# A change to a kernel

A Trainium2 kernel in raw Bass. Each change is traced through the code before it is run; then its result is given, and at the end why.

## The kernel

This version passes the check below. Parts that the changes do not touch are left out, as marked.

~~~python
from contextlib import ExitStack
import numpy as np
import concourse.bass as bass
from concourse import mybir
F32, BF16, I32, U32 = mybir.dt.float32, mybir.dt.bfloat16, mybir.dt.int32, mybir.dt.uint32
ALU = mybir.AluOpType
ACT = mybir.ActivationFunctionType
AX = mybir.AxisListType
P = 128
N, C, EDGES = 3125, 256, 53125
TILES = -(-N // P)
LAST = N - (TILES - 1) * P
PAIRS = -(-EDGES // (2 * P))
ITEMS = PAIRS + TILES - 1
# ... lines 15 to 17 left out
GB = PAIRS // 2
# ... lines 19 to 21 left out
HID = 1024
EXPERTS = 8
# ... lines 24 to 28 left out
        self.eng, self.sem, self.base, self.local, self.per, self.start, self.turns = eng, sem, 0, 0, None, 0, 0
# ... lines 30 to 47 left out
def apart(ph, eng):
    eng.sem_inc(ph.passes, 1)
def ready(t, slots=2):
    return t + slots + 1
def free(t):
    return t + 1
def sweep(eng, n, step):
    with eng.Fori(0, n // 2) as i:
# ... lines 56 to 59 left out
def staggered(eng, n, steps, order=None):
# ... lines 61 to 69 left out
    with eng.Fori(0, (n - depth) // 2) as i:
# ... lines 71 to 74 left out
        turn(done, r, n - done)
def ringed(eng, n, ring, steps):
    assert n % ring == 0
    depth = len(steps) - 1
    steps = [s if s else (lambda t, r, i: None) for s in steps]
    def turn(base, i, r, limit):
        for j, step in enumerate(steps):
            d = r + depth - j
            if d >= 0 and d < limit:
                step(base + d, d % ring, i + d // ring)
    for r in range(-depth, 0):
        turn(0, 0, r, n)
    with eng.Fori(0, n // ring - 1) as i:
        for r in range(ring):
            turn(i * ring, i, r, n)
    for r in range(ring):
        turn(n - ring, n // ring - 1, r, ring)
class Kit:
# ... lines 93 to 99 stand in the diff
        self.iota_row = sb("iota_row", [P, 256], F32)
        self.iota_p = sb("iota_p", [P, 1], F32)
        self.x = sb("x", [P, TILES, C], F32)
        self.h = sb("h", [P, TILES, TABW], F32)
        self.acc = sb("acc", [P, TILES, ACCW], F32)
        self.item_tile = sb("item_tile", [1, ITEMS + 8], I32)
        self.src_of = sb("src_of", [P, SUBP], I32)
        self.dst_in = sb("dst_in", [P, SUBP], F32)
        self.src_hi = sb("src_hi", [P, SUBP], F32)
        self.is_last = sb("is_last", [P, SUBP], F32)
        self.dst_rows = dram("dst_rows", [SUBP, P], BF16)
        self.src_rows = dram("src_rows", [SUBP, P], BF16)
        self.key_rows = dram("key_rows", [SUBP + 1, P], F32)
        self.off_rows = dram("off_rows", [SUBP, P], F32)
        self.kv_table = dram("kv_table", [TILES * P, 512], F32)
        self.h_table = dram("h_table", [TILES * P, TABW], F32)
        self.h_table3 = dram("h_table3", [TILES * P, 257], F32)
        self.routed_in = dram("routed_in", [SLOTS_X * P, C], F32)
        self.routed_out = dram("routed_out", [SLOTS_X * P, C], F32)
    def sb(self, name, shape, dt):
        return self.ctx.enter_context(self.nc.sbuf_tensor(name, shape, dt))
    def dram(self, name, shape, dt):
        return self.nc.dram_tensor(name, shape, dt, kind="Internal").ap()
class Phase:
    def __init__(self, k, name):
        self.k, self.name, self.ctx, self.sems = k, name, ExitStack(), []
# ... lines 126 to 128 left out
    def __exit__(self, *a):
        self.ctx.__exit__(*a)
        self.k.nc.clear_and_free_semaphores(self.sems)
        self.k.nc.all_engine_barrier()
    def sem(self, name):
        self.sems.append(self.k.nc.alloc_semaphore(name=f"{self.name}_{name}"))
        return self.sems[-1]
    def sb(self, name, shape, dt=F32):
        return self.ctx.enter_context(self.k.nc.sbuf_tensor(f"{self.name}_{name}", shape, dt))
    def block(self):
        return self.ctx.enter_context(self.k.nc.Block())
def wide(row):
    return row.rearrange("(a c) -> a c", a=1).to_broadcast([P, row.shape[0]])
def phase_constants(k, rstd, shift):
    nc = k.nc
    with Phase(k, "const") as ph:
        cleared, base, link = ph.sem("cleared"), ph.sem("base"), ph.sem("link")
# ... lines 146 to 149 left out
        def _(pool):
            nc.gpsimd.memset(k.x[:, TILES - 1, :], 0.0).then_inc(cleared, 1)
            nc.gpsimd.iota(k.iota_row[:], pattern=[[1, 256]], base=0, channel_multiplier=0,
# ... lines 153 to 156 left out
        def _(dve):
# ... lines 158 to 161 left out
            v.tensor_scalar(k.ident[:], k.iota_row[:, 0:P], k.iota_p[:, 0:1], None, ALU.is_equal)
            v.tensor_scalar(k.before[:], k.iota_row[:, 0:P], k.iota_p[:, 0:1], None, ALU.is_gt)
# ... lines 164 to 171 left out
        def _(sp):
# ... lines 173 to 176 left out
            sp.wait_ge(cleared, 1)
            sp.dma_start(k.x[0:LAST, TILES - 1, :], k.ins["x"][(TILES - 1) * P:N, :]).then_inc(loaded[-1], 16)
            sp.wait_ge(loaded[-1], 32)
def phase_items(k):
    nc = k.nc
    tail = EDGES - (PAIRS - 1) * 2 * P
    with Phase(k, "items") as ph:
# ... lines 184 to 231 left out
        def _(pe):
            pe.wait_ge(fed, 1)
            for b in range(2):
                mm = nc.tensor.matmul(k.ps[0][0:TILES - 1, 0:1], passed[0:GB, b, :], k.ones[0:GB, 0:1],
                                      start=(b == 0), stop=(b == 1))
            mm.then_inc(made, 1)
            pe.wait_ge(fed, 2)
            nc.tensor.matmul(k.ps[1][:, 0:ITEMS], k.ones[0:TILES - 1, :], stepped[0:TILES - 1, :], start=True, stop=True)
            for b, (k0, m) in enumerate(kb):
                mm = nc.tensor.matmul(k.ps[2 + b][0:m, 0:1], stepped[0:TILES - 1, k0:k0 + m], k.ones[0:TILES - 1, 0:1],
                                      start=True, stop=True)
            mm.then_inc(made, 1)
            pe.wait_ge(fed, 3)
            for a, arr in enumerate((dst, src)):
                for s in range(2):
                    for b in range(2):
                        mm = nc.tensor.matmul(k.ps[4 + 2 * a + s][:, 0:ITEMS], arr[0:GB, b, s * P:(s + 1) * P],
                                              sel[0:GB, b, :], start=(b == 0), stop=(b == 1))
            mm.then_inc(made, 1)
            pe.wait_ge(fed, 4)
            for a, arr in enumerate((dst, src)):
                for q, (k0, m) in enumerate(kb):
                    for b in range(2):
                        mm = nc.tensor.matmul(k.ps[[0, 1][a]][0:m, q * 256:q * 256 + 256], sel[0:GB, b, k0:k0 + m],
                                              arr[0:GB, b, :], start=(b == 0), stop=(b == 1))
            mm.then_inc(made, 1)
        @block.vector
        def _(dve):
# ... lines 260 to 269 left out
            for b in range(2):
                last = v.tensor_scalar(passed[:, b, :], lim[:], dst[:, b, 255:256], None, ALU.is_gt)
# ... lines 272 to 356 left out
def phase_dense(k, name, kb, outs, stage, per_stage, evac, per_evac, loads=(), sb=(), stores=(), exps=None, evac_act=None, ahead=None):
    nc = k.nc
    with Phase(k, name) as ph:
        ph.buf = {n: ph.sb(n, shape, dt) for n, shape, dt in sb}
# ... lines 361 to 366 left out
        ph.capped, ph.exped, ph.summed, ph.divided = (ph.sem(s) for s in ("capped", "exped", "summed", "divided"))
# ... lines 368 to 372 left out
        def _(sp):
            for dst, src in loads:
                sp.dma_start(ph.buf[dst][:] if isinstance(dst, str) else dst, src).then_inc(loaded, 16)
            for last, dst, src in stores:
                sp.wait_ge(taken, ready(last))
                if evac_act:
                    sp.wait_ge(act_taken, ready(last))
# ... lines 380 to 385 left out
        def _(dve):
# ... lines 387 to 392 left out
            def stage_step(t, slot):
                dve.wait_ge(turned, free(t))
# ... lines 395 to 397 left out
            def evac_step(t, slot):
                dve.wait_ge(made, ready(t))
# ... lines 400 to 409 left out
        def _(act):
            act.sem_inc(copied, 2)
            def copy_step(t, slot):
                act.wait_ge(turned, ready(t))
                act.wait_ge(made, free(t))
                nc.scalar.copy(turned_tile[:, slot, :], pst[slot][:, 0:kb * P]).then_inc(copied, 1)
            def exp_step(t, slot):
                act.wait_ge(ph.capped, t + 1)
                act.activation(ph.buf[exps][:, slot, :], ph.buf[exps][:, slot, :], ACT.Exp).then_inc(ph.exped, 1)
            def evac_step(t, slot):
                act.wait_ge(made, ready(t))
# ... lines 421 to 425 left out
        def _(pe):
# ... lines 427 to 430 left out
            def turn_step(t, slot):
                pe.wait_ge(staged, ready(t))
                pe.wait_ge(copied, free(t))
                for b in range(kb):
                    mm = nc.tensor.transpose(pst[slot][:, b * P:(b + 1) * P], staged_tile[:, slot, b * P:(b + 1) * P],
                                             k.ident[:])
                mm.then_inc(turned, 1)
            def product_step(t, slot):
                pe.wait_ge(copied, ready(t))
                pe.wait_ge(taken, free(t))
                if evac_act:
                    pe.wait_ge(act_taken, free(t))
                for j, (w, width) in enumerate(outs):
                    wt = ph.buf[w] if isinstance(w, str) else w
                    for b in range(kb):
                        mm = nc.tensor.matmul(pso[slot][j][:, 0:width], turned_tile[:, slot, b * P:(b + 1) * P],
                                              wt[:, b, 0:width], start=(b == 0), stop=(b == kb - 1))
                mm.then_inc(made, 1)
# ... lines 449 to 456 left out
def row(buf, t, a, b):
    return buf[:, bass.ds(t, 1), a:b].rearrange("p a c -> p (a c)")
# ... lines 459 to 471 left out
        sb=[("wq", [P, 2, C], F32), ("wkv", [P, 2, 2 * C], F32), ("bq", [P, C], F32), ("bkv", [P, 2 * C], F32)],
# ... lines 473 to 475 left out
def load_batches(sp, used, credits, tables, row_in, between=lambda: None):
    def load(b, slot):
        for table, tile in tables:
            sp.dma_start(tile[:, slot, :], item_rows(table, 4 * b, 4)).then_inc(row_in[slot], 16)
# ... lines 480 to 483 left out
        for slot in range(2):
            sp.wait_ge(used, i * 8 + (4 * slot + 4 + credits))
            load(2 * i + (2 + slot), slot)
def phase_attention_edges(k):
    nc = k.nc
    RING = 8
    S = 4
    W = C + HEADS0
    with Phase(k, "edges0") as ph:
        rows = ph.sb("rows", [P, RING, 2, 2 * C])
        index = ph.sb("index", [P, RING, 2], I32)
# ... lines 495 to 497 left out
        hot = ph.sb("hot", [P, S, 2 * P])
# ... lines 499 to 504 left out
        cleared, consts, indexed = ph.sem("cleared"), ph.sem("consts"), ph.sem("indexed")
        gathered = [ph.sem(f"gathered{r}") for r in range(RING)]
        row_in = [ph.sem(f"row_in{s}") for s in range(2)]
        hot_t_made, q_made, multiplied, reduced, clipped, exped, hot_made, weighted, summed, added = (
# ... lines 509 to 523 left out
        def _(pool):
            def gather(t, r, i):
                pool.wait_ge(indexed, t + 1)
                apart(ph, pool)
                for s in range(2):
                    nc.gpsimd.indirect_dma_start(rows[:, r, s, :], None, k.kv_table,
                                                 bass.IndirectOffsetOnAxis(ap=index[:, r, s:s + 1], axis=0)
                                                 ).then_inc(gathered[r], 16)
                if isinstance(t, int) and t == 1:
                    nc.gpsimd.memset(k.acc[:, :, 0:W], 0.0).then_inc(cleared, 1)
# ... lines 534 to 539 left out
        def _(act):
# ... lines 541 to 543 left out
            def one_hot_t(t, r, i):
                act.wait_ge(row_in[r // 4], (i + 1) * 16)
                act.wait_ge(q_made, free(t))
# ... lines 547 to 551 left out
            def exps(t, r, i):
                act.wait_ge(clipped, ready(t, S))
                act.wait_ge(summed, free(t))
                act.activation(out_rows[:, r % S, :, C:W], score[:, r % S, :].rearrange("p (s h) -> p s h", s=2),
                               ACT.Exp).then_inc(exped, 1)
            def one_hot(t, r, i):
                for s in range(2):
                    last = act.activation(hot[:, r % S, s * P:(s + 1) * P], k.iota_row[:, 0:P], ACT.Abs,
                                          bias=k.dst_in[:, bass.ds(2 * t + s, 1)], scale=-1.0)
                last.then_inc(link_h, 1)
# ... lines 562 to 571 left out
        def _(pe):
            pe.sem_inc(q_made, S)
            pe.sem_inc(summed, S)
            def q_of_edges(t, r, i):
                n = pe.value_load(k.item_tile[0:1, bass.ds(t, 1)], min_val=0, max_val=TILES - 1)
                pe.wait_ge(hot_t_made, ready(t, S))
                pe.wait_ge(multiplied, free(t))
                for s in range(2):
                    mm = nc.tensor.matmul(psq[r % S][:, s * C:(s + 1) * C], hot_t[:, r % S, s * P:(s + 1) * P],
                                          row(k.h, n, 0, C), start=True, stop=True)
                mm.then_inc(q_made, 1)
            def sums(t, r, i):
                pe.wait_ge(weighted, ready(t, S))
                pe.wait_ge(exped, ready(t, S))
                pe.wait_ge(hot_made, ready(t, S))
                pe.wait_ge(added, free(t))
                for s in range(2):
                    mm = nc.tensor.matmul(pso[r % S][:, 0:W], hot[:, r % S, s * P:(s + 1) * P], out_rows[:, r % S, s, :],
                                          start=(s == 0), stop=(s == 1))
                mm.then_inc(summed, 1)
            ringed(pe, ITEMS, RING, [q_of_edges, None, None, None, None, sums])
        @block.vector
        def _(dve):
# ... lines 595 to 597 left out
            v.tensor_scalar(minus_p[:], k.iota_p[:], -1.0, None, ALU.mult).then_inc(consts, 1)
            for s in (multiplied, reduced, clipped, weighted, added):
                dve.sem_inc(s, S)
            def stage_index(t, r):
                v.tensor_copy(index[:, r, :], k.src_of[:, bass.ds(2 * t, 2)]).then_inc(indexed, 1)
            def multiply(t, r, i):
                dve.wait_ge(gathered[r], (i + 1) * 32)
                dve.wait_ge(q_made, ready(t, S))
                dve.wait_ge(reduced, t + S - 1)
                v.tensor_tensor(prod[:, r % 2, :], psq[r % S][:, 0:2 * C], rows[:, r, :, 0:C], ALU.mult).then_inc(multiplied, 1)
            def reduce(t, r, i):
                dve.wait_ge(multiplied, ready(t, S))
                dve.wait_ge(exped, free(t))
                v.tensor_reduce(score[:, r % S, :], prod[:, r % 2, :].rearrange("p (g d) -> p g d", d=HD0), AX.X, ALU.add
                                ).then_inc(reduced, 1)
            def clip(t, r, i):
                dve.wait_ge(reduced, ready(t, S))
                v.tensor_scalar(score[:, r % S, :], score[:, r % S, :], 10.0, -10.0, ALU.min, ALU.max).then_inc(clipped, 1)
            def weigh(t, r, i):
                dve.wait_ge(summed, free(t))
                dve.wait_ge(exped, ready(t, S))
                e = out_rows[:, r % S, :, C:W].rearrange("p s (h o) -> p s h o", o=1).to_broadcast([P, 2, HEADS0, HD0])
                v.tensor_tensor(out_rows[:, r % S, :, 0:C].rearrange("p s (h d) -> p s h d", d=HD0),
                                rows[:, r, :, C:2 * C].rearrange("p s (h d) -> p s h d", d=HD0), e, ALU.mult
                                ).then_inc(weighted, 1)
            def add(t, r, i):
                n = dve.value_load(k.item_tile[0:1, bass.ds(t, 1)], min_val=0, max_val=TILES - 1)
                dve.wait_ge(weighted, ready(t, S))
                stage_index(t + RING, r)
                dve.wait_ge(summed, ready(t, S))
                dve.wait_ge(cleared, 1)
                dve.wait_ge(added, t + S)
                v.tensor_tensor(row(k.acc, n, 0, W), row(k.acc, n, 0, W), pso[r % S][:, 0:W], ALU.add
                                ).then_inc(added, 1)
# ... lines 632 to 659 left out
        self.rows, self.turned = ph.sb("rows", [P, 2, C]), ph.sb("turned", [P, 2, 2, P])
# ... lines 661 to 666 left out
def ffn_tensor(k, f, pe, n, wait_rows, wait_up, wait_down, multi):
# ... lines 668 to 672 left out
    def turn(t, slot):
        wait_rows(pe, t, slot)
        pe.wait_ge(f.copies, free(t))
        for b in range(2):
            mm = nc.tensor.transpose(pst[slot][:, b * P:(b + 1) * P], f.rows[:, slot, b:C:2], k.ident[:])
        mm.then_inc(f.turns, 1)
    def up(t, slot):
        wait_up(pe, t, slot)
        pe.wait_ge(f.copies, ready(t))
        pe.wait_ge(f.gelus, free(t))
        w = slot if multi else 0
        for j in range(HID // P):
            for b in range(2):
                mm = nc.tensor.matmul(psh[slot][j // 4][:, (j % 4) * P:(j % 4 + 1) * P], f.w1[:, w, b, j:HID:HID // P],
                                      f.turned[:, slot, b, :], start=(b == 0), stop=(b == 1))
        mm.then_inc(f.ups, 1)
    def down(t, slot):
        wait_down(pe, t, slot)
        pe.wait_ge(f.gelus, ready(t))
        pe.wait_ge(f.taken, free(t))
        w = slot if multi else 0
        for j in range(HID // P):
            mm = nc.tensor.matmul(pso[slot][:, 0:C], f.hidden[:, slot, j, :], f.w2[:, w, j, :],
                                  start=(j == 0), stop=(j == HID // P - 1))
        mm.then_inc(f.downs, 1)
    staggered(pe, n, [turn, up, down])
def turned_copy(k, f, dve, wait_up, multi, affine):
    v = k.nc.vector
    dve.sem_inc(f.copies, 2)
    def copy(t, slot):
        w = slot if multi else 0
        wait_up(dve, t, slot)
        dve.wait_ge(f.turns, ready(t))
        dve.wait_ge(f.ups, free(t))
        ps = k.ps[slot]
        if affine:
            for b in range(2):
                last = v.tensor_scalar(f.turned[:, slot, b, :], ps[:, b * P:(b + 1) * P], f.g[:, w, b:b + 1],
                                       f.b[:, w, b:b + 1], ALU.mult, ALU.add)
        else:
            last = v.tensor_copy(f.turned[:, slot, :, :], ps[:, 0:2 * P].rearrange("p (b n) -> p b n", b=2))
        last.then_inc(f.copies, 1)
    return copy
def ffn_scalar(k, f, act, n, wait_up, multi):
    act.sem_inc(f.gelus, 2)
    def gelu(t, slot):
        w = slot if multi else 0
        wait_up(act, t, slot)
        act.wait_ge(f.ups, ready(t))
        act.wait_ge(f.downs, free(t))
        for j in range(HID // P):
            last = act.activation(f.hidden[:, slot, j, :], k.ps[2 + 2 * slot + j // 4][:, (j % 4) * P:(j % 4 + 1) * P],
                                  ACT.Gelu, bias=f.b1[:, w, j:j + 1])
        last.then_inc(f.gelus, 1)
    act.activation(f.warm[:], k.ones[:, 0:1], ACT.Gelu)
    sweep(act, n, gelu)
def phase_node_ffn(k, rstd, shift):
    nc, a = k.nc, k.ins
    with Phase(k, "ffn0") as ph:
# ... lines 732 to 746 left out
        def _(pe):
            pe.wait_ge(f.weights_in, 16 * len(loads))
            ffn_tensor(k, f, pe, TILES, lambda e, t, s: e.wait_ge(f.rows_ready, ready(t)),
# ... lines 750 to 755 left out
        def _(dve):
# ... lines 757 to 761 left out
            def stage(t, slot):
                dve.wait_ge(f.turns, free(t))
                v.tensor_scalar(f.rows[:, slot, :], row(k.h, t, 0, C), rstd[:, bass.ds(t, 1)], shift[:, bass.ds(t, 1)],
                                ALU.mult, ALU.add).then_inc(f.rows_ready, 1)
            def take(t, slot):
                c.at(t)
                c(v.tensor_tensor(part[:, slot, :], row(k.h, t, 0, C), f.b2[:, 0, :], ALU.add))
                dve.wait_ge(f.downs, ready(t))
                c(v.tensor_tensor(part[:, slot, :], part[:, slot, :], k.ps[6 + slot][:, 0:C], ALU.add))
                v.tensor_tensor(row(k.x, t, 0, C), row(k.x, t, 0, C), part[:, slot, :], ALU.add).then_inc(f.taken, 1)
            staggered(dve, TILES, [stage, turned_copy(k, f, dve, lambda e, t, s: None, False, True), None, take])
class Route:
    def __init__(self, k, ctx, name):
        def sb(n, shape, dt):
            return ctx.enter_context(k.nc.sbuf_tensor(f"{name}_{n}", shape, dt))
# ... lines 777 to 780 left out
def phase_gate(k, name, r, wg, bg, rstd, shift):
    nc = k.nc
    def stage(ph, t, slot, dst, c):
        for d in (row(k.h, t, 0, C), dst):
            last = nc.vector.tensor_scalar(d, row(k.x, t, 0, C), rstd[:, bass.ds(t, 1)], shift[:, bass.ds(t, 1)],
# ... lines 786 to 792 left out
def phase_route(k, name, r):
    nc = k.nc
    TE = TILES * EXPERTS
    with Phase(k, name) as ph:
        hot = ph.sb("hot", [P, 2, TILES, EXPERTS])
        mx = ph.sb("mx", [P, TILES, EXPERTS])
        ix = ph.sb("ix", [P, TILES, EXPERTS], U32)
        which = ph.sb("which", [P, TILES, 2])
# ... lines 801 to 882 left out
def phase_experts(k, name, r, prefix, norm):
# ... lines 884 to 887 left out
    with Phase(k, name) as ph:
# ... lines 889 to 900 left out
        def _(sp):
            def expert(t):
                return sp.value_load(r.expert[0:1, bass.ds(t, 1)], min_val=0, max_val=EXPERTS - 1)
            def load_rows(t, slot):
                sp.wait_ge(f.turns, free(t))
                sp.dma_start(f.rows[:, slot, :], k.routed_in[bass.ds(t * P, P), :]).then_inc(f.rows_in[slot], 16)
            def load_up(t, slot):
                n, s = expert(t), f.up_in[slot]
                sp.wait_ge(f.gelus, free(t))
                sp.dma_start(f.w1[:, slot], w["W1"][bass.ds(n, 1)].rearrange("a (p b) n -> p (a b) n", b=2)).then_inc(s, 16)
                sp.dma_start(f.b1[:, slot, :], w["b1"][bass.ds(n, 1)].rearrange("a (p j) -> p (a j)", p=P)).then_inc(s, 16)
                if norm:
                    for tile, n_ in ((f.g, "ln_g"), (f.b, "ln_b")):
                        sp.dma_start(tile[:, slot, :], w[n_][bass.ds(n, 1)].rearrange("a (p b) -> p (a b)", b=2)).then_inc(s, 16)
            def load_down(t, slot):
                n, s = expert(t), f.down_in[slot]
                sp.wait_ge(f.taken, free(t))
                sp.dma_start(f.w2[:, slot], w["W2"][bass.ds(n, 1)].rearrange("a (p j) n -> p (a j) n", p=P)).then_inc(s, 16)
                sp.dma_start(f.b2[:, slot, :], w["b2"][bass.ds(n, 1)].to_broadcast([P, C])).then_inc(s, 16)
# ... lines 920 to 927 left out
        def _(dve):
            dve.sem_inc(f.taken, 2)
            def take(t, slot):
                down_there(dve, t, slot)
                dve.wait_ge(f.downs, ready(t))
                dve.wait_ge(drained, free(t))
# ... lines 934 to 936 left out
        def _(pool):
            pool.sem_inc(drained, 2)
            def store(t, slot):
                pool.wait_ge(f.taken, ready(t))
                pool.dma_start(k.routed_out[bass.ds(t * P, P), :], result[:, slot, :]).then_inc(stored, 16)
# ... lines 942 to 944 left out
def phase_combine(k, name, r, rstd, shift, last):
    nc = k.nc
    RING = 8
    with Phase(k, name) as ph:
        got = ph.sb("got", [P, RING, C])
        gathered = [ph.sem(f"gathered{i}") for i in range(RING)]
        added, link, stored = ph.sem("added"), ph.sem("link"), ph.sem("stored")
# ... lines 952 to 955 left out
        def _(pool):
            for i, (t, j) in enumerate(steps):
                m_ = P if t < TILES - 1 else LAST
                if i >= RING:
                    pool.wait_ge(added, i - RING + 1)
                nc.gpsimd.indirect_dma_start(got[0:m_, i % RING, :], None, k.routed_out,
                                             bass.IndirectOffsetOnAxis(ap=r.place[0:m_, t, j:j + 1], axis=0)
                                             ).then_inc(gathered[i % RING], 16)
        @block.vector
        def _(dve):
            v, c = nc.vector, Chain(dve, link)
            for i, (t, j) in enumerate(steps):
                m_ = P if t < TILES - 1 else LAST
                dve.wait_ge(gathered[i % RING], 16 * (i // RING + 1))
                if i:
                    dve.wait_ge(added, i)
                v.scalar_tensor_tensor(k.x[0:m_, t, :], got[0:m_, i % RING, :], r.share[0:m_, t, j:j + 1], k.x[0:m_, t, :],
                                       ALU.mult, ALU.add).then_inc(added, 1)
                if m and t % 5 == 4 and j == 1:
                    dve.wait_ge(added, i + 1)
# ... lines 976 to 983 left out
        def _(sp):
            if last:
                for g in range(TILES // 5):
                    n = 5 if g < TILES // 5 - 1 else 4
                    sp.wait_ge(added, 2 * (5 * g + n))
                    sp.dma_start(k.out[5 * g * P:(5 * g + n) * P, :].rearrange("(t p) c -> p t c", p=P),
                                 k.x[:, 5 * g:5 * g + n, :]).then_inc(stored, 16)
                sp.wait_ge(added, 2 * TILES)
# ... lines 992 to 1000 left out
class Spans:
    def __init__(self, k, ctx):
        def sb(n, shape):
            return ctx.enter_context(k.nc.sbuf_tensor(f"span_{n}", shape, BF16))
# ... lines 1005 to 1012 left out
def phase_spans(k, s, layers):
# ... lines 1014 to 1023 left out
    with Phase(k, "spans") as ph:
# ... lines 1025 to 1048 left out
        def _(dve):
            v, c = nc.vector, Chain(dve, link)
            dve.wait_ge(loaded, 16 * (2 + BLK + 8))
            def penalty(dst, flag):
                c(v.tensor_scalar(dst, flag, 1.0, BIG, ALU.subtract, ALU.mult))
            c(v.memset(same[:, :, 0:1], 0.0))
            c(v.tensor_tensor(same[:, :, 1:P], key[:, :, 1:P], key[:, :, 0:P - 1], ALU.is_equal))
            penalty(s.prev[:], same[:])
            c(v.tensor_tensor(same[:, :, 0:P - 1], key[:, :, 1:P], key[:, :, 0:P - 1], ALU.is_equal))
            c(v.memset(same[:, :, P - 1:P], 0.0))
            penalty(s.next[:], same[:])
            c(v.tensor_tensor(same[:, :, P - 1], key[:, :, P - 1], first_next[:], ALU.is_equal))
            c(v.tensor_scalar(same[:], same[:], -1.0, 1.0, ALU.mult, ALU.add))
            c(v.tensor_scalar(low[:], off[:], 0.0, None, ALU.is_ge))
            c(v.tensor_scalar(off[:], off[:], float(P), None, ALU.is_lt))
            c(v.tensor_tensor(low[:], low[:], off[:], ALU.mult))
            penalty(s.in_item[:], low[:])
            c(v.tensor_tensor(same[:], same[:], low[:], ALU.mult))
            dve.sem_inc(flagged, 1)
            for b in range(BLK):
                c(v.tensor_scalar(off[:, b, :], key[:, b, :], key[:, b, 0:1], None, ALU.is_equal))
                c(v.tensor_scalar(low[:, b, :], key[:, b, :], key[:, b, P - 1:P], None, ALU.is_equal))
            penalty(s.head[:], off[:])
            penalty(s.tail[:], low[:])
            c(v.tensor_tensor(s.carry[:, 1:SUBP + 1], first[:, 1:SUBP + 1], last_[:, 0:SUBP], ALU.is_equal))
# ... lines 1074 to 1076 left out
            c(v.tensor_tensor(first[:], first[:], last_[:], ALU.is_equal))
# ... lines 1078 to 1082 left out
            dve.wait_ge(w_loaded, 48 * len(parts))
            for w, (vec, _), wa, wt, av in parts:
                heads, width = vec.shape
                for b in range(wt.shape[1]):
                    for i in range(2):
                        p = prod[:, 0, 0:heads * width]
                        c(v.tensor_tensor(p, wt[:, b, :], av[:, i, :], ALU.mult))
                        c(v.tensor_reduce(wa[:, b, i * heads:(i + 1) * heads], p.rearrange("p (h d) -> p h d", d=width), AX.X, ALU.add))
        @block.tensor
        def _(pe):
            pe.wait_ge(flagged, 1)
            for b in range(BLK):
                mm = nc.tensor.transpose(k.ps[0][:, b * P:(b + 1) * P], same[:, b, :], k.ident[:])
            mm.then_inc(turned, 1)
class Gat:
    def __init__(self, buf, n, heads, width, table):
        self.n, self.H, self.D, self.table = n, heads, width, table
        self.W = heads * (width + 1)
# ... lines 1101 to 1108 stand in the diff
    @staticmethod
    def buffers(k, ctx, heads):
        shapes = {"of_node": [P, 2 * heads, TILES], "of_src": [P, heads, SUBP], "shared": [P, max(2 * heads * SUBP, 8 * ACCW)],
                  "last_max": [P, SUBS, heads + 1], "own": [P, heads, TILES], "inv": [P, heads, TILES]}
        return {n: ctx.enter_context(k.nc.sbuf_tensor(f"gat_{n}", s, F32)) for n, s in shapes.items()}
def phase_gat_dense(k, g, kb, w, wa, ahead, stage, sb, loads):
    nc = k.nc
    H, D = g.H, g.D
    def node(t):
        return k.h[:, bass.ds(t, 1), 0:g.W].rearrange("p a (h d) -> p (a h) d", d=D + 1)
    def evac(ph, t, slot, ps, c):
        v = nc.vector
        apart(ph, c.eng)
        v.tensor_copy(node(t)[:, :, D], k.ones[:, 0:H])
        return v.tensor_copy(g.of_node[:, :, bass.ds(t, 1)].rearrange("p h a -> p (h a)"), ps[1][:, 0:2 * H])
    def evac_act(t, ps):
        return nc.scalar.copy(node(t)[:, :, 0:D], ps[0][:, 0:H * D].rearrange("p (h d) -> p h d", d=D))
    phase_dense(k, f"gat{g.n}", kb, [("w", H * D), (wa, 2 * H)], stage, 0, evac, 0,
                sb=sb + [("w", [P, kb, H * D], F32)], loads=loads + [("w", weights(w))],
                exps="neg" if ahead else None, evac_act=evac_act, ahead=ahead,
                stores=tile_stores(g.table, k.h, g.W))
def phase_gat_scores(k, g):
    nc, H = k.nc, g.H
    RING = 8
    HT = H * TILES
    with Phase(k, f"gat{g.n}_scores") as ph:
        rows = ph.sb("rows", [P, 2, 2, 4 * 256], BF16)
        hot = ph.sb("hot", [P, 4, 2, 256], BF16)
# ... lines 1137 to 1147 left out
        def _(sp):
            load_batches(sp, hots, 4, [(k.src_rows, rows[:, 0]), (k.dst_rows, rows[:, 1])], row_in)
        @block.gpsimd
        def _(pool):
            pool.sem_inc(chosen, 4)
            pool.wait_ge(cut, 1)
            def choose(t, r, i):
                n = pool.value_load(k.item_tile[0:1, bass.ds(t, 1)], min_val=0, max_val=TILES - 1)
                pool.wait_ge(made, free(t))
                apart(ph, pool)
                nc.gpsimd.tensor_copy(of_item[:, r % 4, :, :],
                                      parts[:].rearrange("p c (h t) -> p c h t", t=TILES)[:, :, :, bass.ds(n, 1)]
                                      .rearrange("p c h a -> p c (h a)")).then_inc(chosen, 1)
            ringed(pool, ITEMS, RING, [choose])
        @block.tensor
        def _(pe):
            pe.sem_inc(made, 4)
            pe.wait_ge(cut, 1)
            def products(t, r, i):
                slot = r % 4
                pe.wait_ge(hots, ready(t, 4))
                pe.wait_ge(chosen, ready(t, 4))
                pe.wait_ge(masked, free(t))
                pe.wait_ge(dst_taken, free(t))
                for s in range(2):
                    for p in range(3):
                        nc.tensor.matmul(bank[slot][:, s * HT:(s + 1) * HT], hot[:, slot, 0, s * P:(s + 1) * P],
                                         parts[:, p, 0:HT], start=(p == 0), stop=(p == 2))
                for s in range(2):
                    for p in range(3):
                        mm = nc.tensor.matmul(dst_bank[slot][:, s * 2 * H:(s + 1) * 2 * H],
                                              hot[:, slot, 1, s * P:(s + 1) * P],
                                              of_item[:, slot, p, :], start=(p == 0), stop=(p == 2))
                mm.then_inc(made, 1)
            ringed(pe, ITEMS, RING, [products])
        @block.scalar
        def _(act):
            act.sem_inc(dst_taken, 4)
            def take(t, r, i):
                act.wait_ge(made, ready(t, 4))
                act.copy(g.of_dst[:, :, bass.ds(2 * t, 2)],
                         dst_bank[r % 4][:, 0:4 * H].rearrange("p (s h) -> p h s", s=2)).then_inc(dst_taken, 1)
            ringed(act, ITEMS, RING, [take])
        @block.vector
        def _(dve):
# ... lines 1193 to 1196 left out
            v.memset(g.of_src[:, :, SUBS:SUBP], 0.0)
# ... lines 1198 to 1204 left out
            def one_hots(t, r, i):
                dve.wait_ge(row_in[r // 4], (i + 1) * 32)
                dve.wait_ge(made, free(t))
                if r % 4 == 0:
                    v.tensor_tensor(tile_hot[:, r // 4], k.iota_row[:, 0:TILES].rearrange("p (a n) -> p a n", a=1).to_broadcast([P, 8, TILES]),
                                    k.src_hi[:, bass.ds(2 * t, 8)].rearrange("p (s a) -> p s a", a=1).to_broadcast([P, 8, TILES]),
                                    ALU.is_equal)
                v.tensor_scalar(hot[:, r % 4, :, :], rows[:, :, r // 4, r % 4 * 256:(r % 4 + 1) * 256], k.iota_p[:, 0:1], None,
                                ALU.is_equal).then_inc(hots, 1)
            def mask(t, r, i):
                dve.wait_ge(hots, ready(t, 4))
                dve.wait_ge(made, ready(t, 4))
                dve.wait_ge(picks, free(t))
                v.tensor_tensor(picked[:, r % 2], bank[r % 4][:, 0:2 * HT].rearrange("p (s h n) -> p s h n", s=2, h=H),
                                tile_hot[:, r // 4, r % 4 * 2:r % 4 * 2 + 2].rearrange("p s (a n) -> p s a n", a=1).to_broadcast([P, 2, H, TILES]), ALU.mult
                                ).then_inc(masked, 1)
            def pick(t, r, i):
                dve.wait_ge(masked, ready(t, 4))
                v.tensor_reduce(g.of_src[:, :, bass.ds(2 * t, 2)].rearrange("p h s -> p s h"), picked[:, r % 2], AX.X, ALU.add
                                ).then_inc(picks, 1)
            ringed(dve, ITEMS, RING, [one_hots, None, mask, pick])
def phase_gat_softmax(k, g, s):
    nc, H = k.nc, g.H
    with Phase(k, f"gat{g.n}_softmax") as ph:
# ... lines 1229 to 1237 left out
        def _(pe):
            for h in range(H):
                for b in range(BLK):
                    mm = nc.tensor.transpose(k.ps[h][:, b * P:(b + 1) * P], g.of_src[:, h, b * P:(b + 1) * P], k.ident[:])
                mm.then_inc(turned, 1)
            for way, (data, col) in enumerate(((run, P - 1), (back, 0))):
                pe.wait_ge(scanned, way + 1)
                for b in range(BLK):
                    mm = nc.tensor.transpose(k.ps[4][0:H, b * P:(b + 1) * P], data[:, :, b, col], k.ident[:])
                mm.then_inc(ends_in, 1)
                pe.wait_ge(carried, way + 1)
                for b in range(BLK):
                    mm = nc.tensor.transpose(k.ps[5][:, b * H:(b + 1) * H], into[0:H, b * P:(b + 1) * P], k.ident[0:H, 0:H])
                mm.then_inc(cins, 1)
            pe.wait_ge(passed, 1)
            for h in range(H):
                for b in range(BLK):
                    mm = nc.tensor.transpose(k.ps[h][:, b * P:(b + 1) * P], back[:, h, b, :], k.ident[:])
# ... lines 1256 to 1262 stand in the diff
            act.activation(g.of_src[:], z, ACT.Exp).then_inc(exped, 1)
        @block.vector
        def _(dve):
            v, c = nc.vector, Chain(dve, link)
            def flat(a):
                return a.rearrange("p b e -> p (b e)")
            for h in range(H):
                dve.wait_ge(turned, h + 1)
                c(v.tensor_tensor(flat(back[:, h]), k.ps[h][:, 0:SUBP], flat(s.in_item[:]), ALU.add))
                c.mark(v.tensor_tensor_scan(flat(run[:, h]), flat(s.prev[:]), flat(back[:, h]), -BIG, ALU.add, ALU.max))
            c.wait()
            dve.sem_inc(scanned, 1)
            dve.wait_ge(ends_in, 1)
            c(v.tensor_tensor_scan(ends[0:H, :], s.down[0:H, :], k.ps[4][0:H, 0:SUBP], -BIG, ALU.add, ALU.max))
            c.mark(v.memset(into[0:H, 0:1], -BIG))
            c(v.tensor_tensor(into[0:H, 1:SUBP], ends[0:H, 0:SUBP - 1], s.carry[0:H, 1:SUBP], ALU.add))
            dve.sem_inc(carried, 1)
            dve.wait_ge(cins, 1)
# ... lines 1281 to 1297 left out
            c(v.tensor_copy(cin[:], k.ps[5][:, 0:BLK * H].rearrange("p (b h) -> p b h", h=H)))
            for h in range(H):
                for b in range(BLK):
                    c.mark(v.scalar_tensor_tensor(back[:, h, b, :], s.tail[:, b, :], cin[:, b, h:h + 1], back[:, h, b, :],
                                                  ALU.add, ALU.max))
            c.wait()
            dve.sem_inc(passed, 1)
            top, al_s, al_d = run[:].rearrange("p h b e -> p h (b e)"), g.of_dst[:, 0:H, :], g.of_dst[:, H:2 * H, :]
            for h in range(H):
                dve.wait_ge(back_out, h + 1)
                c(v.tensor_tensor(top[:, h, :], k.ps[h][:, 0:SUBP], al_s[:, h, :], ALU.max))
                c(v.tensor_tensor(g.last_max[:, :, h], top[:, h, 0:SUBS], k.is_last[:, 0:SUBS], ALU.mult))
            c(v.tensor_copy(g.last_max[:, :, H], k.is_last[:, 0:SUBS]))
            c(v.tensor_tensor(top, top, al_d, ALU.add))
            c(v.scalar_tensor_tensor(top, top, 0.2, top, ALU.mult, ALU.max))
            c(v.tensor_tensor(z, g.of_src[:], al_d, ALU.add))
            c(v.scalar_tensor_tensor(z, z, 0.2, z, ALU.mult, ALU.max))
            c(v.tensor_tensor(z, z, top, ALU.subtract))
# ... lines 1316 to 1414 stand in the diff
        alone = ph.sb("alone", [P, 1, TILES])
        top, e = (ph.sb(n, [P, 4, TILES])[:, 0:H, :] for n in ("top", "e"))
        link, shifted, exped = ph.sem("link"), ph.sem("shifted"), ph.sem("exped")
        block = ph.block()
        @block.scalar
        def _(act):
            act.wait_ge(shifted, 1)
            act.activation(g.own[:], e, ACT.Exp).then_inc(exped, 1)
        @block.vector
        def _(dve):
            v, c = nc.vector, Chain(dve, link)
            acc = k.acc[:].rearrange("p t w -> p w t")
            al_s, al_d = g.of_node[:, 0:H, :], g.of_node[:, H:2 * H, :]
            c(v.tensor_scalar(alone[:], acc[:, g.W + H:g.W + H + 1, :], -1.0, 1.0, ALU.mult, ALU.add))
            c(v.tensor_tensor(top, al_s, alone[:].to_broadcast([P, H, TILES]), ALU.mult))
            c(v.tensor_tensor(top, top, acc[:, g.W:g.W + H, :], ALU.add))
            c(v.tensor_tensor(top, top, al_s, ALU.max))
            c(v.tensor_tensor(top, top, al_d, ALU.add))
            c(v.scalar_tensor_tensor(top, top, 0.2, top, ALU.mult, ALU.max))
            c(v.tensor_tensor(e, al_s, al_d, ALU.add))
            c(v.scalar_tensor_tensor(e, e, 0.2, e, ALU.mult, ALU.max))
# ... lines 1436 to 1438 left out
            c(v.tensor_tensor(top, g.own[:], acc[:, D:g.W:D + 1, :], ALU.add))
            c(v.tensor_scalar(top, top, 1e-16, None, ALU.add))
            v.reciprocal(g.inv[:], top)
def stage_attended(k, g):
    nc, H, D = k.nc, g.H, g.D
    def stage(ph, t, slot, dst, c):
        v, part = nc.vector, ph.buf["part"]
        for h in range(H):
            a, b = h * (D + 1), h * (D + 1) + D
            c.mark(v.scalar_tensor_tensor(part[:, slot, h * D:(h + 1) * D], row(k.h, t, a, b), g.own[:, h, bass.ds(t, 1)],
                                          row(k.acc, t, a, b), ALU.mult, ALU.add))
        c.wait()
        for h in range(H):
            last = v.scalar_tensor_tensor(dst[:, h * D:(h + 1) * D], part[:, slot, h * D:(h + 1) * D], g.inv[:, h, bass.ds(t, 1)],
                                          ph.buf["bias"][:, h * D:(h + 1) * D], ALU.mult, ALU.add)
        return last
    return stage
def elu_attended(k, g):
    nc, H, D = k.nc, g.H, g.D
    v = nc.vector
    def add_own(ph, t, slot):
        for h in range(H):
            a, b = h * (D + 1), h * (D + 1) + D
            last = v.scalar_tensor_tensor(ph.buf["part"][:, slot, h * D:(h + 1) * D], row(k.h, t, a, b), g.own[:, h, bass.ds(t, 1)],
                                          row(k.acc, t, a, b), ALU.mult, ALU.add)
        last.then_inc(ph.summed, 1)
    def divide(ph, t, slot):
        part = ph.buf["part"][:, slot, :]
        ph.dve.wait_ge(ph.summed, t + 1)
        for h in range(H):
            cols = slice(h * D, (h + 1) * D)
            last = v.scalar_tensor_tensor(part[:, cols], part[:, cols], g.inv[:, h, bass.ds(t, 1)],
                                          ph.buf["bias"][:, cols], ALU.mult, ALU.add)
        last.then_inc(ph.divided, 1)
        ph.dve.wait_ge(ph.divided, 2 * t + 1)
        v.tensor_scalar(ph.buf["neg"][:, slot, :], part, 0.0, None, ALU.min).then_inc(ph.capped, 1)
        v.tensor_scalar(part, part, 0.0, -1.0, ALU.max, ALU.add).then_inc(ph.divided, 1)
    def stage(ph, t, slot, dst, c):
        c.eng.wait_ge(ph.divided, 2 * t + 2)
        c.eng.wait_ge(ph.exped, t + 1)
        return v.tensor_tensor(dst, ph.buf["part"][:, slot, :], ph.buf["neg"][:, slot, :], ALU.add)
# ... lines 1480 to 1506 left out
def attention_layers(k, rstd, shift):
    a = k.ins
    heads, width = a["L1_gnn_a_src1"].shape
    with ExitStack() as ctx:
        s = Spans(k, ctx)
        buf = Gat.buffers(k, ctx, heads)
# ... lines 1513 to 1518 left out
        ahead, stage, sb, loads, kb = None, stage_normed(k, k.x, rstd, shift), [], [], C // P
        for n, H, D, table in ((1, heads, width, k.h_table), (2, heads, width, k.h_table), (3, 1, C, k.h_table3)):
# ... lines 1521 to 1571 left out
~~~

## The check

Each version is built for the chip and then run in the instruction-level simulator with its race detector on. The run must end, and the outputs must be finite and agree with the reference within bounds. A version can fail by a data race, a semaphore race, a deadlock, NaN or inf, wrong values, a read of memory that it has not written, or a refusal by the build. The simulator fills memory that was never written with NaN and refuses most reads of bytes that still belong to an earlier tile.

## Change 1, to the kernel above

~~~diff
--- before.py
+++ after.py
@@ -93,7 +93,8 @@
     def __init__(self, nc, ctx, ins, out):
         self.nc, self.ctx, self.ins, self.out = nc, ctx, ins, out
         sb, dram = self.sb, self.dram
-        self.ps = [ctx.enter_context(nc.psum_tensor(f"ps{i}", [P, 512], F32)) for i in range(8)]
+        self.psum = ctx.enter_context(nc.psum_tensor("ps", [P, 8, 512], F32))
+        self.ps = [self.psum[:, i, :] for i in range(8)]
         self.ident = sb("ident", [P, P], F32)
         self.ones = sb("ones", [P, P], F32)
         self.before = sb("before", [P, P], F32)
@@ -1101,8 +1102,8 @@
         self.of_node = buf["of_node"][:, 0:2 * heads, :]
         self.of_src = buf["of_src"][:, 0:heads, :]
         self.of_dst = buf["shared"][:, 0:2 * heads * SUBP].rearrange("p (h e) -> p h e", e=SUBP)
-        ring = 8 if heads == 1 else 4
-        self.rows = buf["shared"][:, 0:ring * 2 * self.W].rearrange("p (r s w) -> p r s w", s=2, w=self.W)
+        self.ring = 8 if heads == 1 else 4
+        self.rows = buf["shared"][:, 0:self.ring * 2 * self.W].rearrange("p (r s w) -> p r s w", s=2, w=self.W)
         self.last_max = buf["last_max"][:, :, 0:heads + 1]
         self.own = buf["own"][:, 0:heads, :]
         self.inv = buf["inv"][:, 0:heads, :]
@@ -1256,7 +1257,7 @@
                 mm.then_inc(back_out, 1)
         @block.gpsimd
         def _(pool):
-            nc.gpsimd.memset(k.acc[:, :, 0:g.W + H + 1], 0.0)
+            nc.gpsimd.memset(k.acc[:, :, 0:g.W + H + 2], 0.0)
         @block.scalar
         def _(act):
             act.wait_ge(shifted, 1)
@@ -1316,99 +1317,90 @@
             v.tensor_scalar(z, z, 0.0, None, ALU.min).then_inc(shifted, 1)
 def phase_gat_edges(k, g):
     nc, H, D = k.nc, g.H, g.D
-    S = 4
-    RING = 2 * S if H == 1 else S
-    by_act = H * 3 // 4
-    lo_heads = max(1, H // 2)
-    A = lo_heads * (D + 1)
-    B = g.W - A + H + 1
+    RING, S, BATCH, TURN = g.ring, 4, 4, 8
+    FULL = g.W + H + 1
+    PIECES = 2 if FULL > 512 else 1
+    PIECE = -(-FULL // PIECES)
+    by_act = H // 2
+    by_dve = H - by_act
     with Phase(k, f"gat{g.n}_edges") as ph:
-        rows = [g.rows[:, r] for r in range(RING)]
-        index = ph.sb("index", [P, RING, 2], I32)
-        hot = ph.sb("hot", [P, S, 2, H + 1, P])
-        indexed = ph.sem("indexed")
+        heavy = ph.sb("heavy", [P, S, 2, PIECES * PIECE])
+        hot = ph.sb("hot", [P, 2, 2 * BATCH, P])
         gathered = [ph.sem(f"gathered{r}") for r in range(RING)]
-        bare, weighed, scaled, summed, added = (ph.sem(n) for n in ("bare", "weighed", "scaled", "summed", "added"))
-        psa, psb = k.ps[0:S], k.ps[S:2 * S]
+        marked, weighed, scaled, summed, added, cleared = (
+            ph.sem(n) for n in ("marked", "weighed", "scaled", "summed", "added", "cleared"))
         block = ph.block()
+        def heads(tile, h0, h1):
+            return tile[:, :, h0 * (D + 1):h1 * (D + 1)].rearrange("p s (h d) -> p s h d", d=D + 1)
         @block.gpsimd
         def _(pool):
-            with pool.Fori(0, ITEMS // RING) as i:
-                for r in range(RING):
-                    pool.wait_ge(indexed, i * RING + r + 1)
-                    apart(ph, pool)
-                    for s in range(2):
-                        nc.gpsimd.indirect_dma_start(rows[r][:, s, :], None, g.table,
-                                                     bass.IndirectOffsetOnAxis(ap=index[:, r, s:s + 1], axis=0)
-                                                     ).then_inc(gathered[r], 16)
+            for t in range(ITEMS):
+                r = t % RING
+                if t >= RING:
+                    pool.wait_ge(weighed, t - RING + 1)
+                    if by_act:
+                        pool.wait_ge(scaled, t - RING + 1)
+                for s in range(2):
+                    nc.gpsimd.indirect_dma_start(g.rows[:, r, s, :], None, g.table,
+                                                 bass.IndirectOffsetOnAxis(ap=k.src_of[:, 2 * t + s:2 * t + s + 1], axis=0)
+                                                 ).then_inc(gathered[r], 16)
         @block.scalar
         def _(act):
-            act.sem_inc(scaled, S)
             def scale(t, r, i):
                 slot = r % S
-                act.wait_ge(bare, ready(t, S))
                 act.wait_ge(summed, free(t))
+                last = act.copy(heavy[:, slot, :, g.W:FULL], g.last_max[:, bass.ds(2 * t, 2), :])
+                if by_act:
+                    act.wait_ge(gathered[r % RING], (i * (TURN // RING) + r // RING + 1) * 32)
                 for s in range(2):
-                    for h in range(H - by_act, H):
-                        last = act.mul(hot[:, slot, s, h, :], hot[:, slot, s, H, :],
-                                       g.of_src[:, h, bass.ds(2 * t + s, 1)])
+                    for h in range(by_dve, H):
+                        cols = slice(h * (D + 1), (h + 1) * (D + 1))
+                        last = act.mul(heavy[:, slot, s, cols], g.rows[:, r % RING, s, cols], g.of_src[:, h, bass.ds(2 * t + s, 1)])
                 last.then_inc(scaled, 1)
-            if by_act:
-                ringed(act, ITEMS, RING, [scale])
+            act.wait_ge(cleared, 1)
+            ringed(act, ITEMS, TURN, [scale])
         @block.tensor
         def _(pe):
             pe.sem_inc(summed, S)
             def sums(t, r, i):
                 slot = r % S
-                pe.wait_ge(gathered[r], (i + 1) * 32)
-                pe.wait_ge(weighed, ready(t, S))
-                if by_act:
-                    pe.wait_ge(scaled, ready(t, S))
+                if r % BATCH == 0:
+                    pe.wait_ge(marked, i * (TURN // BATCH) + r // BATCH + 1)
+                pe.wait_ge(weighed, t + 1)
+                pe.wait_ge(scaled, t + 1)
                 pe.wait_ge(added, free(t))
-                for h in range(H):
-                    out = psa[slot][:, h * (D + 1):(h + 1) * (D + 1)] if h < lo_heads else \
-                        psb[slot][:, (h - lo_heads) * (D + 1):(h - lo_heads + 1) * (D + 1)]
+                for q in range(PIECES):
                     for s in range(2):
-                        nc.tensor.matmul(out, hot[:, slot, s, h, :], rows[r][:, s, h * (D + 1):(h + 1) * (D + 1)],
-                                         start=(s == 0), stop=(s == 1))
-                for s in range(2):
-                    mm = nc.tensor.matmul(psb[slot][:, B - H - 1:B], hot[:, slot, s, H, :],
-                                          g.last_max[:, bass.ds(2 * t + s, 1), :].rearrange("p a h -> p (a h)"),
-                                          start=(s == 0), stop=(s == 1))
+                        mm = nc.tensor.matmul(k.ps[2 * slot + q][:, 0:PIECE], hot[:, r // BATCH, r % BATCH * 2 + s, :],
+                                              heavy[:, slot, s, q * PIECE:(q + 1) * PIECE], start=(s == 0), stop=(s == 1))
                 mm.then_inc(summed, 1)
-            ringed(pe, ITEMS, RING, [sums])
+            ringed(pe, ITEMS, TURN, [sums])
         @block.vector
         def _(dve):
             v = nc.vector
-            for n in (bare, weighed, added):
-                dve.sem_inc(n, S)
-            def stage_index(t, r):
-                v.tensor_copy(index[:, r, :], k.src_of[:, bass.ds(2 * t, 2)]).then_inc(indexed, 1)
-            def one_hots(t, r, i):
+            v.memset(heavy[:, :, :, FULL - 1:PIECES * PIECE], 0.0).then_inc(cleared, 1)
+            dve.wait_ge(cleared, 1)
+            dve.sem_inc(added, S)
+            def weigh(t, r, i):
                 slot = r % S
                 dve.wait_ge(summed, free(t))
-                dve.wait_ge(scaled, free(t)) if by_act else None
-                for s in range(2):
-                    last = v.tensor_scalar(hot[:, slot, s, H, :], k.iota_row[:, 0:P], k.dst_in[:, bass.ds(2 * t + s, 1)],
-                                           None, ALU.is_equal)
-                last.then_inc(bare, 1)
-                for s in range(2):
-                    for h in range(H - by_act):
-                        last = v.tensor_scalar(hot[:, slot, s, h, :], k.iota_row[:, 0:P], k.dst_in[:, bass.ds(2 * t + s, 1)],
-                                               g.of_src[:, h, bass.ds(2 * t + s, 1)], ALU.is_equal, ALU.mult)
-                last.then_inc(weighed, 1)
+                if r % BATCH == 0:
+                    v.tensor_tensor(hot[:, r // BATCH],
+                                    k.iota_row[:, 0:P].rearrange("p (a n) -> p a n", a=1).to_broadcast([P, 2 * BATCH, P]),
+                                    k.dst_in[:, bass.ds(2 * t, 2 * BATCH)].rearrange("p (s a) -> p s a", a=1).to_broadcast([P, 2 * BATCH, P]),
+                                    ALU.is_equal).then_inc(marked, 1)
+                dve.wait_ge(gathered[r % RING], (i * (TURN // RING) + r // RING + 1) * 32)
+                alpha = g.of_src[:, 0:by_dve, bass.ds(2 * t, 2)].rearrange("p h (s o) -> p s h o", o=1)
+                v.tensor_tensor(heads(heavy[:, slot], 0, by_dve), heads(g.rows[:, r % RING], 0, by_dve),
+                                alpha.to_broadcast([P, 2, by_dve, D + 1]), ALU.mult).then_inc(weighed, 1)
             def add(t, r, i):
                 slot = r % S
                 n = dve.value_load(k.item_tile[0:1, bass.ds(t, 1)], min_val=0, max_val=TILES - 1)
                 dve.wait_ge(summed, ready(t, S))
-                stage_index(t + RING, r)
                 dve.wait_ge(added, t + S)
-                v.tensor_tensor(row(k.acc, n, 0, A), row(k.acc, n, 0, A), psa[slot][:, 0:A], ALU.add)
-                v.tensor_tensor(row(k.acc, n, A, A + B), row(k.acc, n, A, A + B), psb[slot][:, 0:B], ALU.add
-                                ).then_inc(added, 1)
-            for r in range(RING):
-                stage_index(r, r)
-            ringed(dve, ITEMS, RING, [one_hots, None, add])
+                acc = k.acc[:, bass.ds(n, 1), 0:PIECES * PIECE].rearrange("p a (q c) -> p (a q) c", q=PIECES)
+                v.tensor_tensor(acc, acc, k.psum[:, 2 * slot:2 * slot + PIECES, 0:PIECE], ALU.add).then_inc(added, 1)
+            ringed(dve, ITEMS, TURN, [weigh, None, add])
 def phase_gat_nodes(k, g):
     nc, H, D = k.nc, g.H, g.D
     with Phase(k, f"gat{g.n}_nodes") as ph:
~~~

### Trace

1. Hunks in order.
   - Kit: eight PSUM tensors become one `ps` [P, 8, 512] F32, and `k.ps[i]` becomes a view of bank i.
   - Gat: `ring` is kept as `self.ring`; `self.rows` keeps its shape.
   - Softmax: the pool memset of `k.acc` grows from `g.W + H + 1` to `g.W + H + 2` columns.
   - Edges: `index`, `indexed`, `bare` and `stage_index` go. `heavy`, a batched `hot`, `marked` and `cleared` arrive. Pool is unrolled with offsets from `k.src_of`. ACT and DVE weigh rows into `heavy`, PE does one product per piece, and DVE adds both banks in one instruction.

2. Constants. N = 3125 gives TILES = 25, PAIRS = 208, ITEMS = 232 = 29 * 8. The width of the heads is not printed. D = 128 with H = 4 fits the old split into two banks: W = 516, FULL = 521, PIECES = 2, PIECE = 261, RING = 4, `by_act` = `by_dve` = 2. For H = 1: W = 257, FULL = 259, PIECES = 1, PIECE = 259, RING = 8, `by_act` = 0.

3. PSUM tensor. 8 * 512 * 4 = 16 KiB per partition, which is the whole of PSUM, as eight full banks were before. Each `self.psum[:, i, :]` is a [P, 512] view lying in one bank. Printed uses only slice and rearrange it, as is done elsewhere with views such as `rows[:, 0]`.

4. Does the DVE read of two banks break a rule? `k.psum[:, 2 * slot:2 * slot + PIECES, 0:PIECE]` has a step of 512 floats and rows of 261. The Trainium skill's errata page says that one instruction may read several PSUM banks. It is the only PSUM input of the add, and the other input and the output are SBUF. The product limit of one bank applies to PE, whose output is 261 floats, 1044 bytes. Legal.

5. Does every column of `heavy` have a writer before PE reads? DVE heads 0 and 1 cover 0:258, ACT heads 2 and 3 cover 258:516, and the copy of `last_max` covers 516:521. Column 521 comes from `v.memset(heavy[:, :, :, FULL - 1:PIECES * PIECE], 0.0)`, which covers 520:522 in all four slots. Column 520 is written twice, but `act.wait_ge(cleared, 1)` orders the copy after the memset. PE waits `scaled >= t + 1`, so it too follows the memset. For H = 1: DVE covers 0:257, the copy 257:259, the memset 258:259. No hole remains.

6. Slots of `heavy`. PE starts `summed` at 4. At t = 4, ACT and DVE wait `summed >= 5`, which needs product 0, the last reader of slot 0. At t = 231 they wait 232, which is 4 plus 228 products, 0 to 227. Reuse is ordered.

7. Batched `hot`. At t = 0 DVE writes half 0, at t = 4 half 1, at t = 8 half 0 again. At t = 8 the wait is `summed >= 9`, so products 0 to 4 are done, and half 0 was read by 0 to 3 only. PE at t = 8 (i = 1, r = 0) waits `marked >= 3`, the third mark. At t = 228 the wait is 28 * 2 + 1 + 1 = 58, and the `dst_in` slice is 456:464, inside 2 * ITEMS. The one wait covers the next three items on PE's own queue.

8. Gather ring. For H = 4, pool at t = 4 waits `weighed >= 1` and `scaled >= 1`, so both readers of row slot 0 are finished. DVE at t = 4 (i = 0, r = 4) waits `gathered[0] >= 64`; at t = 231 (i = 28, r = 7) it waits (56 + 1 + 1) * 32 = 1856 = 58 * 32. Could two trips' DMA increments mix? The DMA page of the Trainium skill warns of exactly that for a shared semaphore. Here the next pair is issued only after the readers passed the full count. For H = 1 only DVE reads rows, so waiting on `weighed` alone suffices.

9. Pool offsets. The removed `index` copy is replaced by static columns `2 * t + s`, the largest being 463. `k.src_of` is I32, was finished in an earlier phase, and is not written here. `phase_combine` uses a static column as offset in the same form. The removed `apart` line was an increment on `ph.passes`; no printed new line waits on that.

10. Can the ring lock up? DVE runs weigh 0, weigh 1, then weigh t + 2 followed by add t. Weigh t + 2 needs product t - 2 and gather t + 2, which needs weigh and scale t - 2. Product t needs add t - 4, which precedes it on DVE. Every need points to an earlier item or to an earlier stage of the same item. The prologue, 28 loop trips and the tail from 224 cover each t once; in the tail, weigh stops at d = 7.

11. The add. `dve.wait_ge(added, t + S)` with a start of 4 means add t - 1 is complete, closing the accumulator's read after write. PE for t + 4 waits `added >= t + 5`, so banks 2 * slot and 2 * slot + 1 are not written while DVE reads them. Other slots use other banks.

12. Values. Alpha times the row, then a 0/1 product, equals the old weighted one-hot product. Pads meet zero in `hot`; scores are capped at 0 before Exp. The layout is unchanged: `last_max` sums at 516 to 520, where the nodes phase reads `g.W + H`. Column 521 adds zeros. The 4-D broadcast of alpha, [P, 2, 2, 129], has three free dims as the edges0 `weigh` has.

13. `k.acc` now needs 522 columns for H = 4. ACCW stands on a left-out line that the diff does not change. The printed lines require at least 521 for the old code, so a width of exactly 521 would be refused by the slice or the rearrange. That cannot be settled from the printed lines. The memset reaching `H + 2` covers the extra column before the first add, with a barrier between.

14. Space. Old `hot` was 20480 bytes plus 32 to 64 for `index`; new `heavy` is 16704 and `hot` 8192, together 24896. That is 4.4 KiB more for this phase; the total cannot be formed, and the dense phase with its weights, staged and turned tiles appears of similar size.

15. Forecast. No unordered access was found. The riskiest new access is the cross-bank add into 522 columns: ordering is closed by `dve.wait_ge(summed, ready(t, S))` and `dve.wait_ge(added, t + S)`, initialisation by the widened memset. The residual danger is a refusal by the build if ACCW lacks the extra column. A pass is expected.

Verdict before the run: it passes the check (chance of passing: 77 in 100).

### Result

The version passed the check. It also gave the right result on a Trainium2 chip.

## Why change 1 passed

A near version failed with a data race:

~~~text
RaceCondition: Single-core race (core 0)
WRITE(gat1_edges_hot) without proper synchronization with prior op READ(gat1_edges_hot) which is PE instruction #6404, but this WRITE is only synchronized with PE instructions through #6401.
Prior Instruction I-8673 :  PE Matmult out=[dt.float32@ps_set+2560:[[4096, 128], [1, 261]]] in=[dt.float32@gat1_edges_heavy_set+2349:[[4176, 128], [1, 261]], dt.float32@gat1_edges_hot_set+512:[[2048, 128], [1, 128]]] start_tensor_calc=True stop_tensor_calc=False tile_size=(128, 128) tile_position=(0, 0) 
[cut]
~~~

From that version to this one (the hunks that bear on the fault; 2 others are left out):

~~~diff
--- before.py
+++ after.py
@@ -1318,5 +1318,5 @@
 def phase_gat_edges(k, g):
     nc, H, D = k.nc, g.H, g.D
-    RING, S, BATCH = g.ring, 4, 4
+    RING, S, BATCH, TURN = g.ring, 4, 4, 8
     FULL = g.W + H + 1
     PIECES = 2 if FULL > 512 else 1
@@ -1372,8 +1372,8 @@
                 for q in range(PIECES):
                     for s in range(2):
-                        mm = nc.tensor.matmul(k.ps[2 * slot + q][:, 0:PIECE], hot[:, r // BATCH % 2, r % BATCH * 2 + s, :],
+                        mm = nc.tensor.matmul(k.ps[2 * slot + q][:, 0:PIECE], hot[:, r // BATCH, r % BATCH * 2 + s, :],
                                               heavy[:, slot, s, q * PIECE:(q + 1) * PIECE], start=(s == 0), stop=(s == 1))
                 mm.then_inc(summed, 1)
-            ringed(pe, ITEMS, RING, [sums])
+            ringed(pe, ITEMS, TURN, [sums])
         @block.vector
         def _(dve):
@@ -1386,11 +1386,11 @@
                 dve.wait_ge(summed, free(t))
                 if r % BATCH == 0:
-                    v.tensor_tensor(hot[:, r // BATCH % 2],
+                    v.tensor_tensor(hot[:, r // BATCH],
                                     k.iota_row[:, 0:P].rearrange("p (a n) -> p a n", a=1).to_broadcast([P, 2 * BATCH, P]),
                                     k.dst_in[:, bass.ds(2 * t, 2 * BATCH)].rearrange("p (s a) -> p s a", a=1).to_broadcast([P, 2 * BATCH, P]),
                                     ALU.is_equal).then_inc(marked, 1)
-                dve.wait_ge(gathered[r], (i + 1) * 32)
+                dve.wait_ge(gathered[r % RING], (i * (TURN // RING) + r // RING + 1) * 32)
                 alpha = g.of_src[:, 0:by_dve, bass.ds(2 * t, 2)].rearrange("p h (s o) -> p s h o", o=1)
-                v.tensor_tensor(heads(heavy[:, slot], 0, by_dve), heads(g.rows[:, r], 0, by_dve),
+                v.tensor_tensor(heads(heavy[:, slot], 0, by_dve), heads(g.rows[:, r % RING], 0, by_dve),
                                 alpha.to_broadcast([P, 2, by_dve, D + 1]), ALU.mult).then_inc(weighed, 1)
             def add(t, r, i):
@@ -1401,5 +1401,5 @@
                 acc = k.acc[:, bass.ds(n, 1), 0:PIECES * PIECE].rearrange("p a (q c) -> p (a q) c", q=PIECES)
                 v.tensor_tensor(acc, acc, k.psum[:, 2 * slot:2 * slot + PIECES, 0:PIECE], ALU.add).then_inc(added, 1)
-            ringed(dve, ITEMS, RING, [weigh, None, add])
+            ringed(dve, ITEMS, TURN, [weigh, None, add])
 def phase_gat_nodes(k, g):
     nc, H, D = k.nc, g.H, g.D
~~~

The half of `hot` being rewritten is where this most easily breaks. DVE fills a half once per four items, having waited in that step only on `summed` for `free(t)`. With `TURN` = 8, `r // BATCH` alternates between 0 and 1. At t = 8 the wait is `summed` >= 9: products 0 to 4 are done, and half 0 was read by products 0 to 3.

In the near version the four-head layers ran `ringed` with `RING` = 4, so r stayed in 0 to 3 and `r // BATCH % 2` was always 0. Half 0 was rewritten every four items. At t = 4 the wait `summed` >= 5 covers product 0; the earlier `add` 1 covers product 1. Nothing orders products 2 and 3, which also read half 0, before the rewrite.

The message fits. `gat1_edges_hot_set+512` is half 0, entry 4, so r = 2, s = 0. `ps_set+2560` is bank 5, slot 2, piece 1. The read is #6404 and synchronization reaches #6401, likely the last product of the preceding item.

The deciding rule is from the code: rewriting must follow all four readers. The missing order is named by the message. With one head `RING` is already 8, so the near version alternates there; the message says nothing of that layer.

The trace in hindsight. The forecast was right. Step 7 decided it: its counts at t = 8 and t = 228 (marks 58, slice 456:464) recount correctly.

One slip is in step 14, "4.4 KiB more": 24896 less 20480 + 32 is 4384 bytes, about 4.3 KiB.

Step 2's assumed H = 4, D = 128 agrees with the message: a stride of 4176 is 4 * 2 * 522, and pieces are 261 wide.

The result settles step 13's doubt: `ACCW`, on a left-out line, holds the extra column. It also settles the space in step 14, where "appears of similar size" was a guess. Step 12's "Pads meet zero in `hot`" rested on left-out lines; the values passed.

To carry over. When a buffer filled once per batch is double-buffered by an index taken from the unrolled turn, check that the turn spans two batches for every configuration, and that the wait before refilling covers the last reader of that half, not just the item's own slot.
